# A change to a kernel

A Trainium2 kernel in raw Bass. Each change is traced through the code before it is run; then its result is given, and at the end why.

## The inputs

From the reference program:

~~~python
kernel_name = 'mk_conv_seq_d2_conv_nhwc128_r4_410a8e'
~~~

The reference program's inputs, by name, type and shape:

~~~text
x: float32 [1, 128, 128, 32]
L0_conv_ln1_w: float32 [32]
L0_conv_ln1_b: float32 [32]
L0_conv_left1: float32 [32, 32]
L0_conv_left2: float32 [32, 32]
L0_conv_right1: float32 [32, 32]
L0_conv_right2: float32 [32, 32]
L0_conv_ln2_w: float32 [32]
L0_conv_ln2_b: float32 [32]
L0_conv_out_w: float32 [32, 32]
L0_conv_gate: float32 [32, 32]
L1_conv_W_left: float32 [32, 32]
L1_conv_b_left: float32 [32]
L1_conv_W_right: float32 [32, 32]
L1_conv_b_right: float32 [32]
L1_conv_W_gate: float32 [32, 32]
L1_conv_b_gate: float32 [32]
L1_conv_W_eq: float32 [32, 32]
L1_conv_b_eq: float32 [32]
L1_conv_W_out: float32 [32, 32]
L1_conv_b_out: float32 [32]
L1_conv_ln_scale: float32 [32]
L1_conv_ln_bias: float32 [32]
~~~

## The kernel

This version passes the check below.

~~~python
import concourse.bass as bass
from concourse import mybir
from contextlib import ExitStack
P = 128
CH = 32
GRP = P // CH
CHUNKS = 8
SPC = P // CHUNKS
COLS = SPC * CH
BLK = COLS // P
EPS = 1e-5
MATS = ["left1", "right1", "left2", "right2", "gate0", "out0", "wleft", "weq", "wgate", "wright", "wout"]
VECS = ["ln1_w", "ln1_b", "ln2_w", "ln2_b", "b_left", "b_eq", "b_right", "b_gate", "b_out"]
ROWS = ["ln_scale", "ln_bias"]
SUMS1 = [(0, 8), (8, 16), (16, 32), (32, 48), (48, 64), (64, 96), (96, 112), (112, 128)]
ROOTS1 = [(0, 8), (8, 16), (16, 32), (32, 48), (48, 64), (64, 96), (96, 128)]
TURNS = [(0, 8), (8, 16)] + [(16 * n, 16 * n + 16) for n in range(1, 8)]
OWN_CENTRE = 1
ROOTS3 = [(0, 3), (3, 6), (6, 7), (7, 8)]
def holding(ranges, s):
    return next(n for n, (lo, hi) in enumerate(ranges) if lo <= s < hi)
SCALE_AT = {7: [0], 8: [1], 9: [2]}
BIAS_AT = {7: [0], 8: [1], 9: [2]}
ROOT3_AT = {6: 0, 9: 1}
WARM_UP = 10
SPLIT_FROM = 2
LOW_POOL = []
LOW_DVE = [c for c in range(SPLIT_FROM, CHUNKS) if c not in LOW_POOL]
FIRST2 = 2 * SPC
GATES_FIRST = 3
POOL_SQ = 5
def pair_layers(nc, x, weights, rows, out):
    fp32, fp32r = mybir.dt.float32, mybir.dt.float32r
    ALU, ACT, AX = mybir.AluOpType, mybir.ActivationFunctionType, mybir.AxisListType
    x_tok_dram = x[0].rearrange("s r c -> r s c")
    out_tok_dram = out[0].rearrange("s r c -> r s c")
    n_w = weights.shape[1]
    with ExitStack() as ctx:
        def sb(name, shape, dt=fp32):
            return ctx.enter_context(nc.sbuf_tensor(name, shape, dt))
        def sem(name):
            return ctx.enter_context(nc.semaphore(name))
        w_rep = sb("w_rep", [P, n_w])
        row_rep = sb("row_rep", [P, len(ROWS), CH])
        mask = sb("mask", [P, GRP, CH])
        ident = sb("ident", [P, P])
        center_blk = sb("center_blk", [P, P])
        lr_blk = sb("lr_blk", [P, GRP, 4, CH])
        lr_high = sb("lr_high", [P, GRP, 4, CH], fp32r)
        lr_low = sb("lr_low", [P, GRP, 4, CH], fp32r)
        gate0_blk = sb("gate0_blk", [P, P])
        out0_raw_blk = sb("out0_raw_blk", [P, P])
        out0_scaled = sb("out0_scaled", [P, CH])
        out0_blk = sb("out0_blk", [P, P])
        q_bias = sb("q_bias", [P, 1])
        leq = sb("leq", [P, CH])
        leq_blk = sb("leq_blk", [P, P])
        leq_bias = sb("leq_bias", [P, 1])
        gate1_bias = sb("gate1_bias", [P, 1])
        gate1_blk = sb("gate1_blk", [P, P])
        proj_high = sb("proj_high", [P, 2, P], fp32r)
        proj_low = sb("proj_low", [P, 2, P], fp32r)
        right_blk = sb("right_blk", [P, P])
        right_bias = sb("right_bias", [P, 1])
        wout_mean = sb("wout_mean", [P, 1])
        wout_c = sb("wout_c", [P, CH])
        wout_blk = sb("wout_blk", [P, P])
        x_tok = sb("x_tok", [P, P, CH])
        xc = sb("xc", [P, P, CH])
        sq = sb("sq", [P, P, CH])
        xnT = sb("xnT", [P, CHUNKS, COLS])
        xn_high = sb("xn_high", [P, 3, COLS], fp32r)
        xn_low = sb("xn_low", [P, 3, COLS], fp32r)
        sig_lr = sb("sig_lr", [P, 3, 2 * COLS // 2])
        lr = sb("lr", [P, 2 * CH, P])
        p_sb = sb("p_sb", [P, CH, P])
        acc_p = sb("acc_p", [P, 4, P])
        acc_q = sb("acc_q", [P, 2, 4, P])
        gT = sb("gT", [P, CHUNKS, COLS])
        st = sb("st", [P, 3, P])
        mean = sb("mean", [P, 4, P])
        std = sb("std", [P, 3, P])
        rstd = sb("rstd", [P, 3, P])
        eps = sb("eps", [P, 1])
        t_tok = sb("t_tok", [P, 2, SPC, CH])
        tT = sb("tT", [P, 2, COLS])
        u = sb("u", [P, 2, COLS])
        x1T = sb("x1T", [P, 3, COLS])
        x1_high, x1_low = xn_high, xn_low
        x1_sum = sb("x1_sum", [P, CHUNKS, BLK])
        rsum = sb("rsum", [P, CHUNKS, BLK])
        sig1 = sb("sig1", [P, 2, COLS])
        o_a = sb("o_a", [P, 2, COLS])
        oT = sb("oT", [P, 2, COLS])
        p_sq = sq[:].rearrange("p s c -> p (s c)").rearrange("p (e s) -> p e s", s=P)
        y = lr[:, 0:CH, :].rearrange("p f s -> p (f s)").rearrange("p (s c) -> p s c", c=CH)
        yn = lr[:, CH:2 * CH, :].rearrange("p f s -> p (f s)").rearrange("p (s c) -> p s c", c=CH)
        bank = ctx.enter_context(nc.psum_tensor("bank", [P, 8, COLS], fp32))
        def vec(name):
            i = len(MATS) * CH + VECS.index(name)
            return w_rep[:, i:i + 1]
        def mat(name):
            i = MATS.index(name) * CH
            return w_rep[:, i:i + CH]
        x_in = [sem(f"x_in{b}") for b in range(len(SUMS1))]
        w_in, r_in, x_out = sem("w_in"), sem("r_in"), sem("x_out")
        zeroed, consts, blks, dvw, wstep = sem("zeroed"), sem("consts"), sem("blks"), sem("dvw"), sem("wstep")
        ctr_ready, oscaled, wprod, out0_ready = sem("ctr_ready"), sem("oscaled"), sem("wprod"), sem("out0_ready")
        mean1, centred1_pool, squared1 = sem("mean1"), sem("centred1_pool"), sem("squared1")
        var1, root1, rstd1, xn_ready, xn_pool = sem("var1"), sem("root1"), sem("rstd1"), sem("xn_ready"), sem("xn_pool")
        lr_blk_ready, centre0, less_ready = sem("lr_blk_ready"), sem("centre0"), sem("less_ready")
        step, eps_set, warm = sem("step"), sem("eps_set"), sem("warm")
        proj_split, x1_high_ready, x1_low_ready = sem("proj_split"), sem("x1_high_ready"), sem("x1_low_ready")
        lr_split, xn_high_ready = sem("lr_split"), sem("xn_high_ready")
        xn_low_pool, xn_low_dve = sem("xn_low_pool"), sem("xn_low_dve")
        bo_ps, biases = sem("bo_ps"), sem("biases")
        xnT_ps, xnT_ready = sem("xnT_ps"), sem("xnT_ready")
        lr_ps, lr_sig, lr_ready = sem("lr_ps"), sem("lr_sig"), sem("lr_ready")
        tri_ps, p_ready, psq_ready = sem("tri_ps"), sem("p_ready"), sem("psq_ready")
        accq_pool, var2, root2, rstd2 = sem("accq_pool"), sem("var2"), sem("root2"), sem("rstd2")
        pool_step = sem("pool_step")
        g_ps, g_ready = sem("g_ps"), sem("g_ready")
        t0_ready, t_ready, tT_ps, tT_ready = sem("t0_ready"), sem("t_ready"), sem("tT_ps"), sem("tT_ready")
        q_ps, xT_ps, u_ready, x1_ready = sem("q_ps"), sem("xT_ps"), sem("u_ready"), sem("x1_ready")
        rs_ps, rs_ready, l_ps, g1_ps, sig1_ready = (
            sem("rs_ps"), sem("rs_ready"), sem("l_ps"), sem("g1_ps"), sem("sig1_ready"))
        oa_ready, oT_ready = sem("oa_ready"), sem("oT_ready")
        y_ps, y_ready, ysq_ready, yn_ready = sem("y_ps"), sem("y_ready"), sem("ysq_ready"), sem("yn_ready")
        var3, root3, rstd3 = sem("var3"), sem("root3"), sem("rstd3")
        last_half, half_out = sem("last_half"), sem("half_out")
        scaled, final = sem("scaled"), sem("final")
        TT, Q, XT, L, G, RS, Y = 0, 1, 2, 3, 4, 5, 6
        def low_bits(engine, c, done):
            return engine.tensor_tensor(xn_low[:, c % 3], xnT[:, c], xn_high[:, c % 3],
                                        ALU.subtract).then_inc(done, 1)
        block = ctx.enter_context(nc.Block())
        @block.sync
        def _(sp):
            for b, (lo, hi) in enumerate(SUMS1):
                sp.dma_start(x_tok[:, lo:hi, :], x_tok_dram[:, lo:hi, :]).then_inc(x_in[b], 16)
            for c in range(CHUNKS):
                n = SPC if c < CHUNKS - 1 else SPC // 2
                sp.wait_ge(final, c + 1)
                sp.dma_start(out_tok_dram[:, c * SPC:c * SPC + n, :],
                             sq[:, c * SPC:c * SPC + n, :]).then_inc(x_out, 16)
            sp.wait_ge(x_out, 16 * CHUNKS)
        @block.gpsimd
        def _(pool):
            nc.gpsimd.memset(mask[:], 0.0).then_inc(zeroed, 1)
            nc.gpsimd.memset(ident[:], 0.0).then_inc(zeroed, 1)
            pool.wait_ge(zeroed, 2)
            nc.gpsimd.affine_select(out=ident[:], in_=ident[:], compare_op=ALU.not_equal, fill=1.0,
                                    base=0, pattern=[[-1, P]], channel_multiplier=1).then_inc(consts, 1)
            for g in range(GRP):
                pool.wait_ge(consts, 1 + g)
                nc.gpsimd.memset(mask[g * CH:(g + 1) * CH, g, :], 1.0).then_inc(consts, 1)
            def center(b):
                lo, hi = SUMS1[b]
                pool.wait_ge(mean1, b + 1)
                nc.gpsimd.tensor_tensor(xc[:, lo:hi, :], x_tok[:, lo:hi, :],
                                        mean[:, 0:1, lo:hi].rearrange("p a s -> p s a").to_broadcast([P, hi - lo, CH]),
                                        ALU.subtract).then_inc(centred1_pool, 1)
            def normalise1(n):
                lo, hi = TURNS[n]
                pool.wait_ge(rstd1, holding(ROOTS1, lo) + 1)
                pool.wait_ge(centred1_pool, holding(SUMS1, lo) + 1 - OWN_CENTRE)
                nc.gpsimd.tensor_tensor(xc[:, lo:hi, :], xc[:, lo:hi, :],
                                        rstd[:, 0:1, lo:hi].rearrange("p a s -> p s a").to_broadcast([P, hi - lo, CH]),
                                        ALU.mult).then_inc(xn_pool, 1)
            def block_diagonal(dst, src):
                nc.gpsimd.tensor_tensor(dst.rearrange("p (g c) -> p g c", g=GRP),
                                        src.rearrange("p (a c) -> p a c", a=1).to_broadcast([P, GRP, CH]),
                                        mask[:], ALU.mult).then_inc(blks, 1)
            def low(c):
                pool.wait_ge(xn_high_ready, c - SPLIT_FROM + 1)
                low_bits(nc.gpsimd, c, xn_low_pool)
            pool.wait_ge(consts, 5)
            pool.wait_ge(w_in, 16)
            nc.gpsimd.tensor_scalar(out0_scaled[:], mat("out0"), vec("ln2_w"), None, ALU.mult).then_inc(oscaled, 1)
            block_diagonal(out0_raw_blk[:], mat("out0"))
            nc.gpsimd.tensor_tensor(lr_blk[:],
                                    w_rep[:, 0:4 * CH].rearrange("p (a m c) -> p a m c", a=1, m=4)
                                    .to_broadcast([P, GRP, 4, CH]),
                                    mask[:].rearrange("p g (a c) -> p g a c", a=1).to_broadcast([P, GRP, 4, CH]),
                                    ALU.mult).then_inc(lr_blk_ready, 1)
            center(1)
            for b in range(2, len(SUMS1)):
                center(b)
                normalise1(b - 1)
            for n in range(len(SUMS1) - 1, len(TURNS)):
                normalise1(n)
                if n - 3 in LOW_POOL:
                    low(n - 3)
            for c in LOW_POOL:
                if c > len(TURNS) - 4:
                    low(c)
            block_diagonal(gate0_blk[:], mat("gate0"))
            nc.gpsimd.tensor_tensor(leq[:], mat("wleft"), mat("weq"), ALU.add).then_inc(pool_step, 1)
            nc.gpsimd.tensor_tensor(leq_bias[:], vec("b_left"), vec("b_eq"), ALU.add).then_inc(pool_step, 1)
            pool.wait_ge(pool_step, 2)
            block_diagonal(leq_blk[:], leq[:])
            block_diagonal(gate1_blk[:], mat("wgate"))
            block_diagonal(right_blk[:], mat("wright"))
            pool.wait_ge(dvw, 1)
            block_diagonal(wout_blk[:], wout_c[:])
            pool.wait_ge(blks, 5)
            for n, blk in enumerate((leq_blk, gate1_blk)):
                nc.gpsimd.tensor_copy(proj_high[:, n], blk[:]).then_inc(proj_split, 1)
            pool.wait_ge(proj_split, 2)
            for n, blk in enumerate((leq_blk, gate1_blk)):
                nc.gpsimd.tensor_tensor(proj_low[:, n], blk[:], proj_high[:, n], ALU.subtract).then_inc(proj_split, 1)
            for b in range(1, POOL_SQ):
                pool.wait_ge(psq_ready, b + 1)
                if b > 1:
                    pool.wait_ge(pool_step, 2 + b - 1)
                prev = p_sq[:, 0:4, :] if b == 1 else acc_q[:, 0]
                nc.gpsimd.tensor_tensor(acc_q[:, 0], prev, p_sq[:, 4 * b:4 * b + 4, :],
                                        ALU.add).then_inc(pool_step if b < POOL_SQ - 1 else accq_pool, 1)
            def normalise2(c):
                s = slice(c * SPC, (c + 1) * SPC)
                pool.wait_ge(rstd2, 1 if c < 2 else 2)
                if c >= 2:
                    pool.wait_ge(tT_ps, c - 1)
                nc.gpsimd.tensor_tensor(t_tok[:, c % 2], p_sb[:, :, s].rearrange("p e s -> p s e"),
                                        rstd[:, 1:2, s].rearrange("p a s -> p s a").to_broadcast([P, SPC, CH]),
                                        ALU.mult).then_inc(t_ready, 1)
            def low1(c):
                pool.wait_ge(x1_high_ready, c + 1)
                if c >= 2:
                    pool.wait_ge(l_ps, c - 1)
                nc.gpsimd.tensor_tensor(x1_low[:, c % 2], x1T[:, c % 3], x1_high[:, c % 2],
                                        ALU.subtract).then_inc(x1_low_ready, 1)
            def times_right(c):
                pool.wait_ge(oa_ready, c + 1)
                pool.wait_ge(rs_ready, c + 1)
                if c >= 2:
                    pool.wait_ge(y_ps, c - 1)
                nc.gpsimd.tensor_tensor(oT[:, c % 2].rearrange("p (b k) -> p b k", b=BLK),
                                        o_a[:, c % 2].rearrange("p (b k) -> p b k", b=BLK),
                                        rsum[:, c:c + 1, :].rearrange("p a b -> p b a").to_broadcast([P, BLK, P]),
                                        ALU.mult).then_inc(oT_ready, 1)
            def bias3(c):
                n = SPC if c < CHUNKS - 1 else SPC // 2
                s = slice(c * SPC, c * SPC + n)
                pool.wait_ge(scaled, c + 1)
                nc.gpsimd.tensor_tensor(sq[:, s, :], yn[:, s, :], row_rep[:, 1:2, :].to_broadcast([P, n, CH]),
                                        ALU.add).then_inc(final, 1)
            pool.wait_ge(r_in, 16)
            normalise2(1)
            for i in range(CHUNKS + 2):
                if 0 <= i - 1 < CHUNKS:
                    low1(i - 1)
                if i >= 2:
                    times_right(i - 2)
                if i + 2 < CHUNKS:
                    normalise2(i + 2)
                for c in BIAS_AT.get(i, []):
                    bias3(c)
            for c in range(3, CHUNKS):
                bias3(c)
        @block.scalar
        def _(act):
            act.dma_start(w_rep[:], weights.rearrange("(a p) n -> a p n", a=1).to_broadcast([GRP, CH, n_w])
                          ).then_inc(w_in, 16)
            act.dma_start(row_rep[:], rows.rearrange("(a v) c -> a v c", a=1).to_broadcast([P, len(ROWS), CH])
                          ).then_inc(r_in, 16)
            def square1(b):
                lo, hi = SUMS1[b]
                act.wait_ge(x_in[b], 16)
                nc.scalar.activation(sq[:, lo:hi, :], x_tok[:, lo:hi, :], ACT.Square).then_inc(squared1, 1)
            def root(layer, lo, hi, done):
                nc.scalar.activation(std[:, layer, lo:hi], st[:, layer, lo:hi], ACT.Sqrt, scale=1.0 / CH,
                                     bias=eps[:]).then_inc(done, 1)
            def root1_of(b):
                lo, hi = ROOTS1[b]
                act.wait_ge(var1, holding(SUMS1, hi - 1) + 1)
                root(0, lo, hi, root1)
            def affine1(n):
                lo, hi = TURNS[n]
                c, cols = lo // SPC, slice(lo % SPC * CH, ((hi - 1) % SPC + 1) * CH)
                act.wait_ge(xnT_ps, n + 1)
                nc.scalar.activation(xnT[:, c, cols], bank[:, n % 2, cols], ACT.Identity, bias=vec("ln1_b"),
                                     scale=vec("ln1_w")).then_inc(xnT_ready, 1)
                if c >= SPLIT_FROM:
                    act.wait_ge(xnT_ready, n + 1)
                    nc.scalar.activation(xn_high[:, c % 3], xnT[:, c], ACT.Copy).then_inc(xn_high_ready, 1)
            def sigmoid_lr(c, h):
                j = 2 * c + h
                act.wait_ge(lr_ps, j + 1)
                if j >= 3:
                    act.wait_ge(lr_ready, j - 2)
                lo = 2 + 2 * (j % 3)
                src = bank[:, lo:lo + 2].rearrange("p b (s f) -> p (b s) f", f=4 * CH)
                nc.scalar.activation(sig_lr[:, j % 3].rearrange("p (s f) -> p s f", f=2 * CH),
                                     src[:, :, 0:2 * CH], ACT.Sigmoid).then_inc(lr_sig, 1)
            act.wait_ge(eps_set, 1)
            nc.scalar.activation(std[:, 0, 0:1], eps[:], ACT.Sqrt).then_inc(warm, 1)
            act.wait_ge(warm, 1)
            square1(0)
            square1(1)
            root1_of(0)
            square1(2)
            act.wait_ge(w_in, 16)
            affine1(0)
            root1_of(1)
            square1(3)
            root1_of(2)
            square1(4)
            affine1(1)
            root1_of(3)
            square1(5)
            affine1(2)
            root1_of(4)
            square1(6)
            root1_of(5)
            for c in range(CHUNKS):
                sigmoid_lr(c, 0)
                if c == 0:
                    affine1(3)
                elif c < CHUNKS - 2:
                    affine1(c + 3)
                sigmoid_lr(c, 1)
                if c == 0:
                    square1(7)
                if c == 2:
                    root1_of(6)
            for b in range(8):
                act.wait_ge(tri_ps, b + 1)
                src = bank[:, b].rearrange("p (e s) -> p e s", e=4)
                nc.scalar.activation(p_sb[:, 4 * b:4 * b + 4, :], src, ACT.Copy).then_inc(p_ready, 1)
                nc.scalar.activation(p_sq[:, 4 * b:4 * b + 4, :], src, ACT.Square).then_inc(psq_ready, 1)
            def gate0(c):
                act.wait_ge(g_ps, c + 1)
                nc.scalar.activation(gT[:, c], bank[:, c], ACT.Sigmoid).then_inc(g_ready, 1)
            for c in range(GATES_FIRST):
                gate0(c)
            act.wait_ge(var2, 1)
            root(1, 0, FIRST2, root2)
            def evacuate_tT(c):
                act.wait_ge(tT_ps, c + 1)
                if c >= 2:
                    act.wait_ge(q_ps, c - 1)
                nc.scalar.activation(tT[:, c % 2], bank[:, TT], ACT.Copy).then_inc(tT_ready, 1)
            def high1(c):
                act.wait_ge(x1_ready, BLK * (c + 1))
                if c >= 2:
                    act.wait_ge(l_ps, c - 1)
                nc.scalar.activation(x1_high[:, c % 2], x1T[:, c % 3], ACT.Copy).then_inc(x1_high_ready, 1)
            def sum_of_right(c):
                act.wait_ge(rs_ps, c + 1)
                nc.scalar.activation(rsum[:, c], bank[:, RS, 0:BLK], ACT.Identity,
                                     bias=right_bias[:]).then_inc(rs_ready, 1)
            def gate1(c):
                act.wait_ge(g1_ps, c + 1)
                if c >= 2:
                    act.wait_ge(oa_ready, c - 1)
                nc.scalar.activation(sig1[:, c % 2], bank[:, G], ACT.Sigmoid, bias=gate1_bias[:]
                                     ).then_inc(sig1_ready, 1)
            def evacuate_y(c):
                s = slice(c * SPC, (c + 1) * SPC)
                src = bank[:, Y + c % 2].rearrange("p (s c) -> p s c", c=CH)
                act.wait_ge(y_ps, c + 1)
                nc.scalar.activation(sq[:, s, :], src, ACT.Square).then_inc(ysq_ready, 1)
                nc.scalar.activation(y[:, s, :], src, ACT.Copy).then_inc(y_ready, 1)
            def root3_of(b):
                act.wait_ge(var3, ROOTS3[b][1])
                root(2, ROOTS3[b][0] * SPC, ROOTS3[b][1] * SPC, root3)
            for i in range(CHUNKS + 3):
                if i < CHUNKS:
                    evacuate_tT(i)
                if i == 0:
                    act.wait_ge(var2, 2)
                    root(1, FIRST2, P, root2)
                if i == 1:
                    for c in range(GATES_FIRST, CHUNKS):
                        gate0(c)
                if i == 2:
                    act.wait_ge(biases, 3)
                if 0 <= i - 2 < CHUNKS:
                    sum_of_right(i - 2)
                if 0 <= i - 1 < CHUNKS:
                    high1(i - 1)
                if 0 <= i - 2 < CHUNKS:
                    gate1(i - 2)
                if i in ROOT3_AT:
                    root3_of(ROOT3_AT[i])
                if 0 <= i - 3 < CHUNKS:
                    evacuate_y(i - 3)
            root3_of(2)
            root3_of(3)
            act.wait_ge(last_half, 1)
            act.dma_start(out_tok_dram[:, P - SPC // 2:P, :], sq[:, P - SPC // 2:P, :]).then_inc(half_out, 16)
            act.wait_ge(half_out, 16)
        @block.vector
        def _(dve):
            steps = [0]
            def link(instruction):
                steps[0] += 1
                instruction.then_inc(step, 1)
                dve.wait_ge(step, steps[0])
            def variance1(b):
                lo, hi = SUMS1[b]
                sums, less, squares = mean[:, 1, lo:hi], mean[:, 2, lo:hi], mean[:, 3, lo:hi]
                dve.wait_ge(x_in[b], 16)
                link(nc.vector.tensor_reduce(sums, x_tok[:, lo:hi, :], AX.X, ALU.add))
                nc.vector.tensor_scalar(mean[:, 0, lo:hi], sums, 1.0 / CH, None, ALU.mult).then_inc(mean1, 1)
                nc.vector.scalar_tensor_tensor(out=less, in0=sums, scalar=-1.0 / CH, in1=sums, op0=ALU.mult,
                                               op1=ALU.mult).then_inc(less_ready, 1)
                dve.wait_ge(squared1, b + 1)
                link(nc.vector.tensor_reduce(squares, sq[:, lo:hi, :], AX.X, ALU.add))
                dve.wait_ge(less_ready, b + 1)
                nc.vector.tensor_tensor(st[:, 0, lo:hi], squares, less, ALU.add).then_inc(var1, 1)
            def inverse1(b):
                lo, hi = ROOTS1[b]
                dve.wait_ge(root1, b + 1)
                nc.vector.reciprocal(rstd[:, 0, lo:hi], std[:, 0, lo:hi]).then_inc(rstd1, 1)
                if b < OWN_CENTRE:
                    dve.wait_ge(rstd1, b + 1)
                    dve.wait_ge(centre0, b + 1)
                    nc.vector.tensor_tensor(xc[:, lo:hi, :], xc[:, lo:hi, :],
                                            rstd[:, 0:1, lo:hi].rearrange("p a s -> p s a").to_broadcast([P, hi - lo, CH]),
                                            ALU.mult).then_inc(xn_ready, 1)
            def multiply_lr(c, h):
                j = 2 * c + h
                s = slice(c * SPC + h * SPC // 2, c * SPC + (h + 1) * SPC // 2)
                lo = 2 + 2 * (j % 3)
                src = bank[:, lo:lo + 2].rearrange("p b (s f) -> p (b s) f", f=4 * CH)
                dve.wait_ge(lr_sig, j + 1)
                nc.vector.tensor_tensor(lr[:, :, s].rearrange("p f s -> p s f"), src[:, :, 2 * CH:4 * CH],
                                        sig_lr[:, j % 3].rearrange("p (s f) -> p s f", f=2 * CH),
                                        ALU.mult).then_inc(lr_ready, 1)
            nc.vector.memset(eps[:], EPS).then_inc(eps_set, 1)
            dve.wait_ge(consts, 5)
            nc.vector.scalar_tensor_tensor(out=center_blk[:], in0=mask[:].rearrange("p g c -> p (g c)"),
                                           scalar=-1.0 / CH, in1=ident[:], op0=ALU.mult,
                                           op1=ALU.add).then_inc(ctr_ready, 1)
            variance1(0)
            lo, hi = SUMS1[0]
            nc.vector.tensor_tensor(xc[:, lo:hi, :], x_tok[:, lo:hi, :],
                                    mean[:, 0:1, lo:hi].rearrange("p a s -> p s a").to_broadcast([P, hi - lo, CH]),
                                    ALU.subtract).then_inc(centre0, 1)
            inverse1(0)
            variance1(1)
            variance1(2)
            inverse1(1)
            dve.wait_ge(wprod, 1)
            nc.vector.tensor_tensor(out0_blk[:].rearrange("p (g c) -> p g c", g=GRP),
                                    bank[:, 7, 0:CH].rearrange("p (a c) -> p a c", a=1).to_broadcast([P, GRP, CH]),
                                    mask[:], ALU.mult).then_inc(out0_ready, 1)
            nc.vector.tensor_copy(q_bias[:], bank[:, 7, CH:CH + 1]).then_inc(out0_ready, 1)
            inverse1(2)
            variance1(3)
            variance1(4)
            inverse1(3)
            variance1(5)
            inverse1(4)
            dve.wait_ge(lr_blk_ready, 1)
            link(nc.vector.tensor_copy(lr_high[:], lr_blk[:]))
            nc.vector.tensor_tensor(lr_low[:], lr_blk[:], lr_high[:], ALU.subtract).then_inc(lr_split, 1)
            inverse1(5)
            for c in range(CHUNKS):
                multiply_lr(c, 0)
                if c + 2 in LOW_DVE:
                    dve.wait_ge(xn_high_ready, c + 2 - SPLIT_FROM + 1)
                    low_bits(nc.vector, c + 2, xn_low_dve)
                multiply_lr(c, 1)
                if c == 0:
                    variance1(6)
                if c == 1:
                    variance1(7)
                if c == 2:
                    inverse1(6)
                if c == 2:
                    dve.wait_ge(w_in, 16)
                    link(nc.vector.tensor_reduce(wout_mean[:], mat("wout"), AX.X, ALU.add))
                    link(nc.vector.tensor_scalar(wout_mean[:], wout_mean[:], 1.0 / CH, None, ALU.mult))
                    nc.vector.tensor_scalar(wout_c[:], mat("wout"), wout_mean[:], None, ALU.subtract).then_inc(dvw, 1)
            dve.wait_ge(bo_ps, 1)
            dve.wait_ge(blks, 5)
            nc.vector.tensor_tensor(leq_bias[:], leq_bias[:], bank[:, 1, 0:1], ALU.subtract).then_inc(biases, 1)
            nc.vector.tensor_tensor(gate1_bias[:], vec("b_gate"), bank[:, 1, 1:2], ALU.subtract).then_inc(biases, 1)
            link(nc.vector.tensor_tensor(right_bias[:], vec("b_right"), bank[:, 1, 2:3], ALU.subtract))
            nc.vector.tensor_scalar(right_bias[:], right_bias[:], float(P), None, ALU.mult).then_inc(biases, 1)
            def tick(instruction):
                steps[0] += 1
                instruction.then_inc(step, 1)
                return steps[0]
            for b in range(1, 7):
                dve.wait_ge(p_ready, b + 1)
                prev = p_sb[:, 0:4, :] if b == 1 else acc_p[:]
                link(nc.vector.tensor_tensor(acc_p[:], prev, p_sb[:, 4 * b:4 * b + 4, :], ALU.add))
                if b > POOL_SQ:
                    dve.wait_ge(psq_ready, b + 1)
                    prev = p_sq[:, 4 * POOL_SQ:4 * POOL_SQ + 4, :] if b == POOL_SQ + 1 else acc_q[:, 1]
                    link(nc.vector.tensor_tensor(acc_q[:, 1], prev, p_sq[:, 4 * b:4 * b + 4, :], ALU.add))
            def add_last_p(s):
                return tick(nc.vector.tensor_tensor(acc_p[:, :, s], acc_p[:, :, s], p_sb[:, 28:32, s], ALU.add))
            def variance2(s, p):
                q = tick(nc.vector.tensor_tensor(acc_q[:, 1, :, s], acc_q[:, 1, :, s], p_sq[:, 28:32, s], ALU.add))
                dve.wait_ge(step, p)
                p = tick(nc.vector.tensor_tensor(acc_p[:, 0:2, s], acc_p[:, 0:2, s], acc_p[:, 2:4, s], ALU.add))
                dve.wait_ge(step, q)
                q = tick(nc.vector.tensor_tensor(acc_q[:, 0, :, s], acc_q[:, 0, :, s], acc_q[:, 1, :, s], ALU.add))
                dve.wait_ge(step, p)
                p = tick(nc.vector.tensor_tensor(acc_p[:, 0, s], acc_p[:, 0, s], acc_p[:, 1, s], ALU.add))
                dve.wait_ge(step, q)
                q = tick(nc.vector.tensor_tensor(acc_q[:, 0, 0:2, s], acc_q[:, 0, 0:2, s], acc_q[:, 0, 2:4, s],
                                                 ALU.add))
                dve.wait_ge(step, p)
                p = tick(nc.vector.tensor_tensor(acc_p[:, 1, s], acc_p[:, 0, s], acc_p[:, 0, s], ALU.mult))
                dve.wait_ge(step, q)
                q = tick(nc.vector.tensor_tensor(acc_q[:, 0, 0, s], acc_q[:, 0, 0, s], acc_q[:, 0, 1, s], ALU.add))
                dve.wait_ge(step, q)
                nc.vector.scalar_tensor_tensor(out=st[:, 1, s], in0=acc_p[:, 1, s], scalar=-1.0 / CH,
                                               in1=acc_q[:, 0, 0, s], op0=ALU.mult, op1=ALU.add).then_inc(var2, 1)
            first, rest = slice(0, FIRST2), slice(FIRST2, P)
            dve.wait_ge(p_ready, 8)
            p = add_last_p(first)
            dve.wait_ge(psq_ready, 8)
            dve.wait_ge(accq_pool, 1)
            variance2(first, p)
            p = add_last_p(rest)
            dve.wait_ge(root2, 1)
            nc.vector.reciprocal(rstd[:, 1, first], std[:, 1, first]).then_inc(rstd2, 1)
            dve.wait_ge(rstd2, 1)
            nc.vector.tensor_tensor(t_tok[:, 0], p_sb[:, :, 0:SPC].rearrange("p e s -> p s e"),
                                    rstd[:, 1:2, 0:SPC].rearrange("p a s -> p s a").to_broadcast([P, SPC, CH]),
                                    ALU.mult).then_inc(t0_ready, 1)
            variance2(rest, p)
            dve.wait_ge(root2, 2)
            nc.vector.reciprocal(rstd[:, 1, rest], std[:, 1, rest]).then_inc(rstd2, 1)
            def residual0(c):
                dve.wait_ge(q_ps, c + 1)
                dve.wait_ge(g_ready, c + 1)
                link(nc.vector.scalar_tensor_tensor(out=u[:, c % 2], in0=bank[:, Q], scalar=q_bias[:], in1=gT[:, c],
                                                    op0=ALU.add, op1=ALU.mult))
                dve.wait_ge(xT_ps, c + 1)
                if c >= 3:
                    dve.wait_ge(y_ps, c - 2)
                for j in range(BLK):
                    b = slice(j * P, (j + 1) * P)
                    nc.vector.scalar_tensor_tensor(out=x1T[:, c % 3, b], in0=bank[:, XT, b], scalar=vec("b_out"),
                                                   in1=u[:, c % 2, b], op0=ALU.add, op1=ALU.add,
                                                   accum_out=x1_sum[:, c, j:j + 1]).then_inc(x1_ready, 1)
            def gated1(c):
                dve.wait_ge(l_ps, c + 1)
                dve.wait_ge(sig1_ready, c + 1)
                if c >= 2:
                    dve.wait_ge(oT_ready, c - 1)
                nc.vector.scalar_tensor_tensor(out=o_a[:, c % 2], in0=bank[:, L], scalar=leq_bias[:],
                                               in1=sig1[:, c % 2], op0=ALU.add, op1=ALU.mult).then_inc(oa_ready, 1)
            def variance3(c):
                s = slice(c * SPC, (c + 1) * SPC)
                dve.wait_ge(ysq_ready, c + 1)
                nc.vector.tensor_reduce(st[:, 2, s], sq[:, s, :], AX.X, ALU.add).then_inc(var3, 1)
            def inverse3(b):
                lo, hi = ROOTS3[b][0] * SPC, ROOTS3[b][1] * SPC
                dve.wait_ge(root3, b + 1)
                nc.vector.reciprocal(rstd[:, 2, lo:hi], std[:, 2, lo:hi]).then_inc(rstd3, 1)
            def scale3(c, lo=None, hi=None):
                s = slice(c * SPC if lo is None else lo, (c + 1) * SPC if hi is None else hi)
                n = s.stop - s.start
                dve.wait_ge(rstd3, next(n for n, (lo, hi) in enumerate(ROOTS3) if lo <= c < hi) + 1)
                dve.wait_ge(y_ready, c + 1)
                link(nc.vector.tensor_tensor(yn[:, s, :], y[:, s, :],
                                             rstd[:, 2:3, s].rearrange("p a s -> p s a").to_broadcast([P, n, CH]),
                                             ALU.mult))
                nc.vector.tensor_tensor(yn[:, s, :], yn[:, s, :], row_rep[:, 0:1, :].to_broadcast([P, n, CH]),
                                        ALU.mult).then_inc(scaled, 1)
            dve.wait_ge(out0_ready, 2)
            for i in range(CHUNKS + 2):
                if 0 <= i - 1 < CHUNKS:
                    residual0(i - 1)
                for c in SCALE_AT.get(i, []):
                    scale3(c)
                if 0 <= i - 4 < CHUNKS:
                    variance3(i - 4)
                if 0 <= i - 2 < CHUNKS:
                    gated1(i - 2)
                if i in ROOT3_AT:
                    inverse3(ROOT3_AT[i])
            scale3(3)
            variance3(6)
            scale3(4)
            variance3(7)
            inverse3(2)
            scale3(5)
            inverse3(3)
            scale3(6)
            lo = (CHUNKS - 1) * SPC
            for h in (lo, lo + SPC // 2):
                scale3(7, h, h + SPC // 2)
            dve.wait_ge(scaled, CHUNKS + 1)
            h = lo + SPC // 2
            nc.vector.tensor_tensor(sq[:, h:lo + SPC, :], yn[:, h:lo + SPC, :],
                                    row_rep[:, 1:2, :].to_broadcast([P, SPC // 2, CH]), ALU.add).then_inc(last_half, 1)
        @block.tensor
        def _(pe):
            def transpose_xn(n):
                lo, hi = TURNS[n]
                if n < OWN_CENTRE:
                    pe.wait_ge(xn_ready, n + 1)
                else:
                    pe.wait_ge(xn_pool, n + 1 - OWN_CENTRE)
                if n >= 2:
                    pe.wait_ge(xnT_ready, n - 1)
                for s in range(lo, hi, GRP):
                    k = s % SPC * CH
                    last = nc.tensor.transpose(bank[:, n % 2, k:k + P],
                                               xc[:, s:s + GRP, :].rearrange("p s c -> p (s c)"), ident[:])
                last.then_inc(xnT_ps, 1)
            def project_lr(c, h):
                j = 2 * c + h
                pe.wait_ge(xnT_ready, holding(TURNS, 8 * j) + 1)
                if j >= 3:
                    pe.wait_ge(lr_ready, j - 2)
                if j == 2 * SPLIT_FROM:
                    pe.wait_ge(lr_split, 1)
                if c in LOW_POOL:
                    pe.wait_ge(xn_low_pool, LOW_POOL.index(c) + 1)
                elif c in LOW_DVE:
                    pe.wait_ge(xn_low_dve, LOW_DVE.index(c) + 1)
                for n in range(2):
                    if j == 1 and n == 1:
                        transpose_xn(2)
                    k = 2 * h + n
                    b, cols = 2 + 2 * (j % 3) + n, slice(k * P, (k + 1) * P)
                    if c < SPLIT_FROM:
                        last = nc.tensor.matmul(bank[:, b], xnT[:, c, cols],
                                                lr_blk[:].rearrange("p g m c -> p (g m c)"), start=True, stop=True)
                        continue
                    high, low = (w[:].rearrange("p g m c -> p (g m c)") for w in (lr_high, lr_low))
                    nc.tensor.matmul(bank[:, b], xn_high[:, c % 3, cols], high, start=True, stop=False)
                    nc.tensor.matmul(bank[:, b], xn_high[:, c % 3, cols], low, start=False, stop=False)
                    last = nc.tensor.matmul(bank[:, b], xn_low[:, c % 3, cols], high, start=False, stop=True)
                last.then_inc(lr_ps, 1)
            pe.wait_ge(consts, 5)
            for _ in range(WARM_UP):
                nc.tensor.matmul(bank[:, 6, 0:P], ident[:], ident[:], start=True, stop=True)
            pe.wait_ge(ctr_ready, 1)
            pe.wait_ge(oscaled, 1)
            nc.tensor.matmul(bank[:, 7, 0:CH], center_blk[:], out0_scaled[:], start=True, stop=True)
            pe.wait_ge(blks, 1)
            nc.tensor.matmul(bank[:, 7, CH:CH + 1], out0_raw_blk[:], vec("ln2_b"), start=True, stop=True
                             ).then_inc(wprod, 1)
            transpose_xn(0)
            pe.wait_ge(lr_blk_ready, 1)
            for c in range(CHUNKS):
                if c == 1:
                    pe.wait_ge(out0_ready, 2)
                project_lr(c, 0)
                if c == 0:
                    transpose_xn(1)
                elif c < CHUNKS - 2:
                    transpose_xn(c + 3)
                project_lr(c, 1)
                if c == 0:
                    transpose_xn(3)
            pe.wait_ge(blks, 6)
            pe.wait_ge(xnT_ready, len(TURNS))
            for n, blk in enumerate((leq_blk, gate1_blk, right_blk)):
                last = nc.tensor.matmul(bank[:, 1, n:n + 1], blk[:], vec("b_out"), start=True, stop=True)
            last.then_inc(bo_ps, 1)
            pe.wait_ge(lr_ready, 2 * CHUNKS)
            for e in range(CH):
                if e == 4:
                    pe.wait_ge(biases, 3)
                last = nc.tensor.matmul(bank[:, e // 4, (e % 4) * P:(e % 4 + 1) * P], lr[:, e, :], lr[:, CH + e, :],
                                        start=True, stop=True)
                if e % 4 == 3:
                    last.then_inc(tri_ps, 1)
            def project_gate0(c):
                pe.wait_ge(psq_ready, c + 1)
                nc.tensor.matmul(bank[:, c], gate0_blk[:], xnT[:, c], start=True, stop=True).then_inc(g_ps, 1)
            def transpose_x(c):
                if c:
                    pe.wait_ge(x1_ready, BLK * c)
                else:
                    pe.wait_ge(g_ready, XT + 1)
                for j in range(BLK):
                    s = c * SPC + j * GRP
                    last = nc.tensor.transpose(bank[:, XT, j * P:(j + 1) * P],
                                               x_tok[:, s:s + GRP, :].rearrange("p s c -> p (s c)"), ident[:])
                last.then_inc(xT_ps, 1)
            for c in range(6):
                project_gate0(c)
            transpose_x(0)
            def transpose_t(c):
                if c == 0:
                    pe.wait_ge(t0_ready, 1)
                else:
                    pe.wait_ge(t_ready, c)
                pe.wait_ge(tT_ready, c) if c else pe.wait_ge(g_ready, TT + 1)
                for j in range(BLK):
                    last = nc.tensor.transpose(bank[:, TT, j * P:(j + 1) * P],
                                               t_tok[:, c % 2, j * GRP:(j + 1) * GRP, :].rearrange("p s c -> p (s c)"),
                                               ident[:])
                last.then_inc(tT_ps, 1)
            def project_q(c):
                pe.wait_ge(tT_ready, c + 1)
                if c:
                    pe.wait_ge(x1_ready, BLK * c - 3)
                else:
                    pe.wait_ge(g_ready, Q + 1)
                nc.tensor.matmul(bank[:, Q], out0_blk[:], tT[:, c % 2], start=True, stop=True).then_inc(q_ps, 1)
                if c:
                    transpose_x(c)
            def project_sums(c):
                pe.wait_ge(x1_ready, BLK * (c + 1))
                pe.wait_ge(rs_ready, c) if c else pe.wait_ge(g_ready, CHUNKS)
                nc.tensor.matmul(bank[:, RS, 0:BLK], right_blk[:], x1_sum[:, c], start=True, stop=True
                                 ).then_inc(rs_ps, 1)
            def project_split(c, b, n, done):
                nc.tensor.matmul(bank[:, b], proj_high[:, n], x1_high[:, c % 2], start=True, stop=False)
                nc.tensor.matmul(bank[:, b], proj_low[:, n], x1_high[:, c % 2], start=False, stop=False)
                pe.wait_ge(x1_low_ready, c + 1)
                nc.tensor.matmul(bank[:, b], proj_high[:, n], x1_low[:, c % 2], start=False, stop=True
                                 ).then_inc(done, 1)
            def project_1(c):
                pe.wait_ge(x1_high_ready, c + 1)
                if c:
                    pe.wait_ge(sig1_ready, c)
                else:
                    pe.wait_ge(proj_split, 4)
                project_split(c, G, 1, g1_ps)
                if c:
                    pe.wait_ge(oa_ready, c)
                project_split(c, L, 0, l_ps)
            def center_y(c):
                b = Y + c % 2
                if c >= 2:
                    pe.wait_ge(y_ready, c - 1)
                elif c == 0:
                    pe.wait_ge(g_ready, CHUNKS)
                for j in range(BLK):
                    k = slice(j * P, (j + 1) * P)
                    nc.tensor.matmul(bank[:, b, k], x1T[:, c % 3, k], center_blk[:], start=j == 0, stop=False,
                                     skip_group_check=True)
            def project_y(c):
                b = Y + c % 2
                pe.wait_ge(oT_ready, c + 1)
                for j in range(BLK):
                    k = slice(j * P, (j + 1) * P)
                    last = nc.tensor.matmul(bank[:, b, k], oT[:, c % 2, k], wout_blk[:], start=False,
                                            stop=j == BLK - 1, skip_group_check=True)
                last.then_inc(y_ps, 1)
            for i in range(CHUNKS + 3):
                if i < CHUNKS:
                    transpose_t(i)
                if i < 2:
                    project_gate0(6 + i)
                if 0 <= i - 1 < CHUNKS:
                    project_q(i - 1)
                if 0 <= i - 2 < CHUNKS:
                    project_sums(i - 2)
                if 0 <= i - 3 < CHUNKS:
                    center_y(i - 3)
                if 0 <= i - 2 < CHUNKS:
                    project_1(i - 2)
                if 0 <= i - 3 < CHUNKS:
                    project_y(i - 3)
def kernel(**inputs):
    import numpy as _np
    import concourse.bacc as _bacc
    from concourse import mybir as _mybir
    from concourse.bass_utils import run_bass_kernel_spmd as _run
    a = {k: _np.asarray(v) for k, v in inputs.items()}
    mats = [a["L0_conv_" + n] for n in ("left1", "right1", "left2", "right2", "gate", "out_w")]
    mats += [a["L1_conv_W_" + n] for n in ("left", "eq", "gate", "right", "out")]
    vecs = [a["L0_conv_" + n] for n in ("ln1_w", "ln1_b", "ln2_w", "ln2_b")]
    vecs += [a["L1_conv_b_" + n] for n in ("left", "eq", "right", "gate", "out")]
    rows = [a["L1_conv_ln_scale"], a["L1_conv_ln_bias"]]
    arrays = {
        "in_x": _np.ascontiguousarray(a["x"]),
        "in_weights": _np.concatenate(mats + [v[:, None] for v in vecs], axis=1),
        "in_rows": _np.stack(rows),
    }
    nc = _bacc.Bacc("TRN2", target_bir_lowering=False, num_devices=1)
    args = [nc.dram_tensor(n, v.shape, _mybir.dt.from_np(v.dtype), kind="ExternalInput").ap()
            for n, v in arrays.items()]
    args.append(nc.dram_tensor("out", a["x"].shape, _mybir.dt.float32, kind="ExternalOutput").ap())
    pair_layers(nc, *args)
    r = _run(nc, [arrays], core_ids=[0])
    return r.results[0]["out"]
~~~

## The check

Each version is built for the chip and then run in the instruction-level simulator with its race detector on. The run must end, and the outputs must be finite and agree with the reference within bounds. A version can fail by a data race, a semaphore race, a deadlock, NaN or inf, wrong values, a read of memory that it has not written, or a refusal by the build. The simulator fills memory that was never written with NaN and refuses most reads of bytes that still belong to an earlier tile.

## Change 1, to the kernel above

~~~diff
--- before.py
+++ after.py
@@ -13,7 +13,7 @@
 VECS = ["ln1_w", "ln1_b", "ln2_w", "ln2_b", "b_left", "b_eq", "b_right", "b_gate", "b_out"]
 ROWS = ["ln_scale", "ln_bias"]
 SUMS1 = [(0, 8), (8, 16), (16, 32), (32, 48), (48, 64), (64, 96), (96, 112), (112, 128)]
-ROOTS1 = [(0, 8), (8, 16), (16, 32), (32, 48), (48, 64), (64, 96), (96, 128)]
+ROOTS1 = [(0, 8), (8, 16), (16, 32), (32, 48), (48, 64), (64, 128)]
 TURNS = [(0, 8), (8, 16)] + [(16 * n, 16 * n + 16) for n in range(1, 8)]
 OWN_CENTRE = 1
 ROOTS3 = [(0, 3), (3, 6), (6, 7), (7, 8)]
@@ -24,10 +24,11 @@
 ROOT3_AT = {6: 0, 9: 1}
 WARM_UP = 10
 SPLIT_FROM = 2
-LOW_POOL = []
+LOW_POOL = [2]
 LOW_DVE = [c for c in range(SPLIT_FROM, CHUNKS) if c not in LOW_POOL]
 FIRST2 = 2 * SPC
-GATES_FIRST = 3
+GATE0_BANK = [0, 1, 3, 4, 5, 6, 7, 3]
+GATES_FIRST = 2
 POOL_SQ = 5
 def pair_layers(nc, x, weights, rows, out):
     fp32, fp32r = mybir.dt.float32, mybir.dt.float32r
@@ -111,6 +112,7 @@
         lr_blk_ready, centre0, less_ready = sem("lr_blk_ready"), sem("centre0"), sem("less_ready")
         step, eps_set, warm = sem("step"), sem("eps_set"), sem("warm")
         proj_split, x1_high_ready, x1_low_ready = sem("proj_split"), sem("x1_high_ready"), sem("x1_low_ready")
+        lr_high_ready = sem("lr_high_ready")
         lr_split, xn_high_ready = sem("lr_split"), sem("xn_high_ready")
         xn_low_pool, xn_low_dve = sem("xn_low_pool"), sem("xn_low_dve")
         bo_ps, biases = sem("bo_ps"), sem("biases")
@@ -187,13 +189,10 @@
             for b in range(2, len(SUMS1)):
                 center(b)
                 normalise1(b - 1)
+                if b == 5:
+                    low(LOW_POOL[0])
             for n in range(len(SUMS1) - 1, len(TURNS)):
                 normalise1(n)
-                if n - 3 in LOW_POOL:
-                    low(n - 3)
-            for c in LOW_POOL:
-                if c > len(TURNS) - 4:
-                    low(c)
             block_diagonal(gate0_blk[:], mat("gate0"))
             nc.gpsimd.tensor_tensor(leq[:], mat("wleft"), mat("weq"), ALU.add).then_inc(pool_step, 1)
             nc.gpsimd.tensor_tensor(leq_bias[:], vec("b_left"), vec("b_eq"), ALU.add).then_inc(pool_step, 1)
@@ -218,7 +217,7 @@
                                         ALU.add).then_inc(pool_step if b < POOL_SQ - 1 else accq_pool, 1)
             def normalise2(c):
                 s = slice(c * SPC, (c + 1) * SPC)
-                pool.wait_ge(rstd2, 1 if c < 2 else 2)
+                pool.wait_ge(rstd2, max(1, min(c, 3)))
                 if c >= 2:
                     pool.wait_ge(tT_ps, c - 1)
                 nc.gpsimd.tensor_tensor(t_tok[:, c % 2], p_sb[:, :, s].rearrange("p e s -> p s e"),
@@ -309,21 +308,23 @@
             affine1(1)
             root1_of(3)
             square1(5)
+            act.wait_ge(lr_blk_ready, 1)
+            nc.scalar.activation(lr_high[:], lr_blk[:], ACT.Copy).then_inc(lr_high_ready, 1)
             affine1(2)
             root1_of(4)
-            square1(6)
-            root1_of(5)
             for c in range(CHUNKS):
                 sigmoid_lr(c, 0)
                 if c == 0:
                     affine1(3)
                 elif c < CHUNKS - 2:
                     affine1(c + 3)
+                if c == 0:
+                    square1(6)
                 sigmoid_lr(c, 1)
                 if c == 0:
                     square1(7)
-                if c == 2:
-                    root1_of(6)
+                if c == 1:
+                    root1_of(5)
             for b in range(8):
                 act.wait_ge(tri_ps, b + 1)
                 src = bank[:, b].rearrange("p (e s) -> p e s", e=4)
@@ -331,7 +332,7 @@
                 nc.scalar.activation(p_sq[:, 4 * b:4 * b + 4, :], src, ACT.Square).then_inc(psq_ready, 1)
             def gate0(c):
                 act.wait_ge(g_ps, c + 1)
-                nc.scalar.activation(gT[:, c], bank[:, c], ACT.Sigmoid).then_inc(g_ready, 1)
+                nc.scalar.activation(gT[:, c], bank[:, GATE0_BANK[c]], ACT.Sigmoid).then_inc(g_ready, 1)
             for c in range(GATES_FIRST):
                 gate0(c)
             act.wait_ge(var2, 1)
@@ -372,7 +373,7 @@
                     act.wait_ge(var2, 2)
                     root(1, FIRST2, P, root2)
                 if i == 1:
-                    for c in range(GATES_FIRST, CHUNKS):
+                    for c in range(GATES_FIRST, 5):
                         gate0(c)
                 if i == 2:
                     act.wait_ge(biases, 3)
@@ -382,6 +383,9 @@
                     high1(i - 1)
                 if 0 <= i - 2 < CHUNKS:
                     gate1(i - 2)
+                if i == 1:
+                    for c in range(5, CHUNKS):
+                        gate0(c)
                 if i in ROOT3_AT:
                     root3_of(ROOT3_AT[i])
                 if 0 <= i - 3 < CHUNKS:
@@ -454,10 +458,8 @@
             inverse1(3)
             variance1(5)
             inverse1(4)
-            dve.wait_ge(lr_blk_ready, 1)
-            link(nc.vector.tensor_copy(lr_high[:], lr_blk[:]))
+            dve.wait_ge(lr_high_ready, 1)
             nc.vector.tensor_tensor(lr_low[:], lr_blk[:], lr_high[:], ALU.subtract).then_inc(lr_split, 1)
-            inverse1(5)
             for c in range(CHUNKS):
                 multiply_lr(c, 0)
                 if c + 2 in LOW_DVE:
@@ -466,10 +468,9 @@
                 multiply_lr(c, 1)
                 if c == 0:
                     variance1(6)
+                    variance1(7)
                 if c == 1:
-                    variance1(7)
-                if c == 2:
-                    inverse1(6)
+                    inverse1(5)
                 if c == 2:
                     dve.wait_ge(w_in, 16)
                     link(nc.vector.tensor_reduce(wout_mean[:], mat("wout"), AX.X, ALU.add))
@@ -528,7 +529,8 @@
                                     ALU.mult).then_inc(t0_ready, 1)
             variance2(rest, p)
             dve.wait_ge(root2, 2)
-            nc.vector.reciprocal(rstd[:, 1, rest], std[:, 1, rest]).then_inc(rstd2, 1)
+            for s in (slice(FIRST2, FIRST2 + SPC), slice(FIRST2 + SPC, P)):
+                nc.vector.reciprocal(rstd[:, 1, s], std[:, 1, s]).then_inc(rstd2, 1)
             def residual0(c):
                 dve.wait_ge(q_ps, c + 1)
                 dve.wait_ge(g_ready, c + 1)
@@ -670,13 +672,16 @@
                 if e % 4 == 3:
                     last.then_inc(tri_ps, 1)
             def project_gate0(c):
-                pe.wait_ge(psq_ready, c + 1)
-                nc.tensor.matmul(bank[:, c], gate0_blk[:], xnT[:, c], start=True, stop=True).then_inc(g_ps, 1)
+                b = GATE0_BANK[c]
+                pe.wait_ge(psq_ready, b + 1)
+                if b in GATE0_BANK[:c]:
+                    pe.wait_ge(g_ready, GATE0_BANK.index(b) + 1)
+                nc.tensor.matmul(bank[:, b], gate0_blk[:], xnT[:, c], start=True, stop=True).then_inc(g_ps, 1)
             def transpose_x(c):
                 if c:
                     pe.wait_ge(x1_ready, BLK * c)
                 else:
-                    pe.wait_ge(g_ready, XT + 1)
+                    pe.wait_ge(psq_ready, XT + 1)
                 for j in range(BLK):
                     s = c * SPC + j * GRP
                     last = nc.tensor.transpose(bank[:, XT, j * P:(j + 1) * P],
@@ -684,7 +689,8 @@
                 last.then_inc(xT_ps, 1)
             for c in range(6):
                 project_gate0(c)
-            transpose_x(0)
+                if c == 3:
+                    transpose_x(0)
             def transpose_t(c):
                 if c == 0:
                     pe.wait_ge(t0_ready, 1)
@@ -747,10 +753,12 @@
             for i in range(CHUNKS + 3):
                 if i < CHUNKS:
                     transpose_t(i)
-                if i < 2:
-                    project_gate0(6 + i)
+                if i == 0:
+                    project_gate0(6)
                 if 0 <= i - 1 < CHUNKS:
                     project_q(i - 1)
+                if i == 1:
+                    project_gate0(7)
                 if 0 <= i - 2 < CHUNKS:
                     project_sums(i - 2)
                 if 0 <= i - 3 < CHUNKS:
~~~

### Trace

1. The hunks in order.
   - `ROOTS1` drops to six ranges, the last being (64, 128).
   - `LOW_POOL = [2]` makes `LOW_DVE` [3..7]. `GATE0_BANK` is new, and `GATES_FIRST` is 2.
   - New semaphore `lr_high_ready`.
   - Pool: `low(2)` moves inside the centre loop at b == 5, and the other calls of `low` go. `normalise2` waits `rstd2` for `max(1, min(c, 3))`.
   - ScalarE: it writes `lr_high`, `square1(6)` moves, and `root1_of(5)` moves to c == 1. Gate 0 reads `GATE0_BANK[c]` and is split 2/3/3.
   - VectorE: it waits `lr_high_ready`. `variance1(7)` and `inverse1(5)` move, and the second layer-2 reciprocal is split in two.
   - TensorE: `project_gate0` uses the new banks, `transpose_x(0)` comes earlier with a `psq_ready` wait, and `project_gate0(7)` follows `project_q(0)`.

2. `ROOTS1`. `root1_of(5)` waits `var1` for holding(SUMS1, 127)+1 = 8. VectorE calls `variance1(7)` in trip c=0, before `inverse1(5)` in c=1. `normalise1(5)` to `normalise1(8)` have lo = 64, 80, 96, 112, so all wait `rstd1 >= 6`, which is `inverse1(5)`. ScalarE calls `root1_of` for 0..5 and VectorE calls `inverse1` for 0..5, so the counts match. st and std cover 64:128 in full.

3. Does the early part deadlock?
   - Pool at b=5 runs `center(5)` (mean1 6), `normalise1(4)` (rstd1 5), then `low(2)`, which waits `xn_high_ready >= 1`.
   - That increment follows `affine1(3)`, since TURNS[3] is chunk 2. It waits `xnT_ps >= 4`.
   - `transpose_xn(3)` needs `xn_pool >= 3`, from `normalise1(1..3)`, all earlier on Pool, and `xnT_ready >= 2`.
   - `inverse1(4)` needs `root1_of(4)`, which ScalarE reaches after `affine1(2)`. That needs `transpose_xn(2)` inside `project_lr(0,1)`, with `xnT_ready >= 2` and `xn_pool >= 2`. No cycle.

4. First trips. ScalarE c=0: `sigmoid_lr(0,0)`, `affine1(3)`, `square1(6)`, `sigmoid_lr(0,1)`, `square1(7)`. VectorE c=0: two multiplies, then variance 6 and 7, needing `squared1` 7 and 8. Both come without waiting for a later VectorE result. `squared1` still increments in the order of b.
   ScalarE c=1: `sigmoid_lr(1,0)`, `affine1(4)` with xnT_ps 5, `sigmoid_lr(1,1)` with lr_ready 1 already met, and `root1_of(5)` with var1 8 met.
   TensorE at c=2 issues `project_lr(2,0)` and then `transpose_xn(5)`, which waits `xn_pool >= 5`. Pool's `center(6)` has mean1 7 from trip c=0, and rstd1 6 comes in VectorE trip c=1. Its `centred1_pool` wait of 5 is met by `center(1..5)`. The last, `transpose_xn(8)` at c=5, has xn_pool 8 from `normalise1(8)`. The chain moves.

5. The `xn_low` and `xn_high` rings. `project_lr(2,0)` waits `xn_low_pool >= 1`; chunks 3..7 wait `xn_low_dve` 1..5, in VectorE's order. Does chunk 5, in slot 2 like chunk 2, overwrite anything early? `affine1(6)` follows `sigmoid_lr(3,0)`, which waits `lr_ps >= 7`. TensorE reached that after both chunk 2 projections, which waited for Pool's low. VectorE writes `xn_low` slot 2 for chunk 5 after lr_sig 7 and xn_high_ready 4. Ordered.

6. `lr_high`. ScalarE waits `lr_blk_ready`, and the Pool write of `lr_blk` needs only consts and w_in, so it cannot block. An ACTIVATE Copy from fp32 to fp32r in SBUF is the form already used for `xn_high`. VectorE's subtraction waits `lr_high_ready`, which also carries the order after Pool's write of `lr_blk`. TensorE reads high and low only from j=4, after `lr_split >= 1`, so the ScalarE write is ordered through VectorE. The removed `lr_blk_ready` wait and `link` leave no bare read; `link` counts in Python, so `step` stays consistent.

7. `sq` is reused as `p_sq`. ScalarE writes `p_sq` after `tri_ps`, and TensorE waited `lr_ready >= 16`. VectorE's reductions of sq each passed through `link` in trip 0, before those multiplies. Closed.

8. `rstd2`. The increments are 1 for 0:32, 2 for 32:48 and 3 for 48:128. `normalise2(1)` waits 1, chunk 2 (32:48) waits 2, chunk 3 (48:64) waits 3, and chunks 4..7 wait 3. Both reciprocals follow `root2 >= 2`. Each range is covered exactly.

9. Gate banks against the triangle results. For c=0..6 the banks are 0,1,3,4,5,6,7, with `psq_ready` waits 1,2,4,5,6,7,8. ScalarE's Copy of a bank precedes the Square that increments this, on a strict FIFO engine. Bank 2 is left to `transpose_x(0)`, which waits `psq_ready >= 3`; no gate uses it, so dropping the g_ready wait exposes nothing. Its first reader, `residual0(0)`, waits xT_ps 1. The Trainium skill's PSUM page says engines must stay apart per bank and quadrant; these waits do that.

10. Bank 3 has two gates. `project_gate0(7)` waits g_ready for index(3)+1 = 3, which is `gate0(2)`'s read. Later users:
   - TT (bank 0) waits g_ready 1, which is gate 0 in bank 0.
   - Q (bank 1) waits 2, gate 1 in bank 1.
   - RS, L, G and Y (banks 5, 3, 4, 6 and 7) start at i=2 or later. `project_sums(0)` waits `g_ready >= 8` first in that trip, ahead of `project_1(0)`.
   So gate 7 in bank 3 is read before L overwrites it.

11. Does the new gate order hang?
   - TensorE i=1: `transpose_t(1)`, `project_q(0)` (tT_ready 1, g_ready 2), then gate 7, waiting g_ready 3.
   - ScalarE i=1: `evacuate_tT(1)` (tT_ps 2, already issued), gates 2..4 (g_ps 3..5), `high1(0)`, gates 5..7.
   - `high1(0)` needs x1_ready 4. `residual0(0)` needs q_ps 1, g_ready 1 and xT_ps 1, all issued before TensorE can block on gate 7, and gate 2 precedes `high1(0)` on ScalarE.
   - At i=2, `project_q(1)` needs tT_ready 2 and `project_sums(0)` needs g_ready 8; ScalarE supplies both before `evacuate_tT(2)`.
   `residual0(c)` waits g_ready c+1, and gates still complete in the order of c, as do the g_ps increments.

12. `high1(0)` writes `xn_high` slot 0 under its alias. All projections finished before the triangle, so it is free. `normalise2(2)` reuses t_tok slot 0 after tT_ps 1, and `normalise2(3)` takes slot 1 after tT_ps 2. SBUF does not grow; one semaphore is added.

13. Weighing: no fault was found. The riskiest new access is gate 7 in bank 3, closed before it by `pe.wait_ge(g_ready, GATE0_BANK.index(b) + 1)` and after it by `project_sums(0)`'s wait for g_ready 8. The next is Pool's earlier `low(2)`, whose producer chain needs only Pool's `normalise1(3)`. The forecast is a pass.

Verdict before the run: it passes the check (chance of passing: 93 in 100).

### Result

The version passed the check.

## Why change 1 passed

A near version deadlocked:

~~~text
DeadlockException: Deadlock detected!
simulate(): machine quiescent with 24 timeline(s) still parked — deadlock:
  core 0 I-1173: parked on SemWait { wait: SyncWait { sync_type: semaphore, id: 158, ant_name: Some("g_ready"), wait_mode: sem_ge_imm, wait_value: Some(3), wait_reg: None }, receive_overhead_ns: 29 }
  core 0 I-168: parked on SemWait { wait: SyncWait { sync_type: semaphore, id: 155, ant_name: Some("rstd2"), wait_mode: sem_ge_imm, wait_value: Some(2), wait_reg: None }, receive_overhead_ns: 8 }
[cut]
~~~

From that version to this one (the hunks that bear on the fault; 4 others are left out):

~~~diff
--- before.py
+++ after.py
@@ -28,4 +28,5 @@
 LOW_DVE = [c for c in range(SPLIT_FROM, CHUNKS) if c not in LOW_POOL]
 FIRST2 = 2 * SPC
+GATE0_BANK = [0, 1, 3, 4, 5, 6, 7, 3]
 GATES_FIRST = 2
 POOL_SQ = 5
@@ -672,11 +673,14 @@
                     last.then_inc(tri_ps, 1)
             def project_gate0(c):
-                pe.wait_ge(psq_ready, c + 1)
-                nc.tensor.matmul(bank[:, c], gate0_blk[:], xnT[:, c], start=True, stop=True).then_inc(g_ps, 1)
+                b = GATE0_BANK[c]
+                pe.wait_ge(psq_ready, b + 1)
+                if b in GATE0_BANK[:c]:
+                    pe.wait_ge(g_ready, GATE0_BANK.index(b) + 1)
+                nc.tensor.matmul(bank[:, b], gate0_blk[:], xnT[:, c], start=True, stop=True).then_inc(g_ps, 1)
             def transpose_x(c):
                 if c:
                     pe.wait_ge(x1_ready, BLK * c)
                 else:
-                    pe.wait_ge(g_ready, XT + 1)
+                    pe.wait_ge(psq_ready, XT + 1)
                 for j in range(BLK):
                     s = c * SPC + j * GRP
@@ -686,5 +690,6 @@
             for c in range(6):
                 project_gate0(c)
-            transpose_x(0)
+                if c == 3:
+                    transpose_x(0)
             def transpose_t(c):
                 if c == 0:
~~~

The easiest place to break is TensorE's `transpose_x(0)`, which is issued before `transpose_t(0)`. ScalarE does only gates 0 and 1 (`GATES_FIRST = 2`) before it waits `tT_ps >= 1` in `evacuate_tT(0)`, and `transpose_t(0)` supplies that.

The near version had `pe.wait_ge(g_ready, XT + 1)`, value 3, in `transpose_x(0)`. Gate 2 comes only in ScalarE's trip i=1, so TensorE and ScalarE wait on each other. The message shows `g_ready` parked at 3. The park on `rstd2` at 2 is likely Pool's `normalise2(2)`: the second `root2` lies behind `evacuate_tT(0)`.

This version waits `psq_ready, XT + 1` instead. ScalarE supplies it before any gate. It is enough because `GATE0_BANK` leaves bank 2 unused, so only the Copy and Square of the triangle result must be finished there. The same number 3 on `g_ready` remains in `project_gate0(7)`, but after `transpose_t(1)`, so ScalarE can reach gate 2.

In the original kernel `GATES_FIRST = 3` put gate 2 ahead of `evacuate_tT(0)` and protected the old wait. The deciding rule, that each engine's stream stops at an unmet wait, is read from the code and shown by the message.

The trace in hindsight. The forecast was right. Steps 9 and 11 decided it, with the dropped `g_ready` wait and the order around gate 7; neither spelled out that keeping the old wait would hang.

Step 7 is false: "each passed through `link` in trip 0". Of the eight `sq` reductions, six precede the loop; only those of `variance1(6)` and `variance1(7)` are in trip 0.

Step 13 is false: "needs only Pool's `normalise1(3)`". ScalarE reaches `affine1(3)` after `lr_blk_ready` too, another Pool product; it is also earlier on Pool, so no cycle forms.

The pass settles the doubts about the Pool order and bank 3 in the simulator; the chip is not run.

To carry over. When a change gives accumulator banks a new assignment or delays some readers, check for every wait on those readers whether the engine that supplies them first needs something issued after that wait, and whether the bank now needs that reader at all.
